# A change to a kernel

A Trainium2 kernel in raw Bass. Each change is traced through the code before it is run; then its result is given, and at the end why.

## The inputs

From the reference program:

~~~python
kernel_name = 'mk_recurrent_d2_jaxref_r8_09d4a2'
~~~

The reference program's inputs, by name, type and shape:

~~~text
L0_attn_x: float32 [1, 1024, 256]
L0_attn_wq: float32 [256, 16, 128]
L0_attn_wk: float32 [256, 16, 128]
L0_attn_wv: float32 [256, 16, 128]
L0_attn_wo: float32 [16, 128, 256]
L0_attn_q_scale: float32 [128]
L0_attn_k_scale: float32 [128]
L0_ffn_router_w: float32 [32, 256]
L0_ffn_e_bias: float32 [32]
L0_ffn_W_gate: float32 [32, 256, 128]
L0_ffn_W_up: float32 [32, 256, 128]
L0_ffn_W_down: float32 [32, 128, 256]
L0_ffn_shared_gate: float32 [256, 256]
L0_ffn_shared_up: float32 [256, 256]
L0_ffn_shared_down: float32 [256, 256]
L1_attn_Wq: float32 [256, 128]
L1_attn_Wk: float32 [256, 128]
L1_attn_Wkg1: float32 [256, 16]
L1_attn_Wkg2: float32 [16, 128]
L1_attn_bkg2: float32 [128]
L1_attn_Wv: float32 [256, 256]
L1_attn_Wg: float32 [256, 256]
L1_attn_bg: float32 [256]
L1_attn_Wo: float32 [256, 256]
L1_attn_ln1_w: float32 [256]
L1_attn_ln2_w: float32 [256]
L1_attn_W1: float32 [256, 704]
L1_attn_W3: float32 [256, 704]
L1_attn_W2: float32 [704, 256]
L1_ffn_router_w: float32 [256, 64]
L1_ffn_router_bias: float32 [64]
L1_ffn_wg: float32 [64, 256, 64]
L1_ffn_wu: float32 [64, 256, 64]
L1_ffn_wd: float32 [64, 64, 256]
L1_ffn_swg: float32 [2, 256, 256]
L1_ffn_swu: float32 [2, 256, 256]
L1_ffn_swd: float32 [2, 256, 256]
~~~

## The kernel

This version passes the check below. Parts that the changes do not touch are left out, as marked.

~~~python
import concourse.bass as bass
import numpy as np
from concourse import mybir
from contextlib import ExitStack
F32 = mybir.dt.float32
F16 = mybir.dt.float16
I32 = mybir.dt.int32
U32 = mybir.dt.uint32
ALU = mybir.AluOpType
ACT = mybir.ActivationFunctionType
AX = mybir.AxisListType
P = 128
# ... lines 13 to 16 left out
HALF = 512
# ... lines 18 to 21 left out
WSCALE = 64.0
E0, NG0, GE0, TKG0, K0, I0 = 32, 8, 4, 3, 4, 128
CAP = int(np.ceil(1.25 * T / E0))
# ... lines 25 to 31 left out
HID = 704
# ... lines 33 to 95 left out
def layer_norm(nc, env, tag, x, xn, xnT, interleaved=False, loads=None, side=None, stats=None,
               squares=None):
    sem, ident, psum = env["sem"], env["ident"], env["psum"]
    with ExitStack() as local:
# ... lines 100 to 109 left out
        with nc.Block() as block:
# ... lines 111 to 133 left out
            def _(act):
                act.wait_ge(var_ready, 1)
                act.activation(std[:, :], var[:, :], ACT.Sqrt).then_inc(std_ready, 1)
                for n in range(NT):
                    act.wait_ge(xT_ready, n + 1)
                    act.activation(xnT[:, :, n * P:(n + 1) * P],
                                   psum[:, n % 2, 0:D].rearrange("p (c t) -> p c t", c=DC),
                                   ACT.Copy).then_inc(evac_done, 1)
# ... lines 142 to 163 left out
def route0(nc, env, router_w, e_bias):
    sem, psum, ident = env["sem"], env["psum"], env["ident"]
# ... lines 166 to 168 left out
    with ExitStack() as local:
        def tmp(name, shape, dt=F32):
# ... lines 171 to 184 left out
        sg, up = tmp("sg", [P, 2, HALF]), tmp("up", [P, 2, HALF])
        w3_loaded = [sem(f"r0_w3_{i}") for i in range(3)]
        wT_ready, wT_done, gu_ready, silu_done, up_done, h_ready = (sem("r0_" + s) for s in ("wT", "wTd", "gu", "si", "up", "h"))
# ... lines 188 to 204 left out
        with nc.Block() as block:
# ... lines 206 to 213 left out
            def _(pe):
# ... lines 215 to 232 left out
                def shared_gate_up(step):
                    t, ic = step // IC, step % IC
                    if step >= 2:
                        pe.wait_ge(up_done, step - 1)
# ... lines 237 to 251 left out
                pe.wait_ge(up_done, 2 * IC)
# ... lines 253 to 272 left out
            def _(act):
                act.wait_ge(rwT_ready, 1)
                act.activation(rwT[:, :, :], turned, ACT.Copy).then_inc(rwT_done, 1)
                act.wait_ge(logits_ready, 1)
                act.activation(prob[:, :, :], logits, ACT.Sigmoid).then_inc(prob_ready, 1)
                for i in range(3):
                    act.wait_ge(wT_ready, i + 1)
                    act.activation(w3T[i][:, :, :], psum[:, i, :].rearrange("p (c x) -> p c x", c=2),
                                   ACT.Copy).then_inc(wT_done, 1)
                def weights_high(e):
                    act.wait_ge(env["expert_loaded"][e], 48)
                    act.activation(w_h[e][:, :, :], wf[e][:, :, :], ACT.Copy, scale=WSCALE).then_inc(w_high, 1)
                    act.wait_ge(w_high, 2 * e + 1)
                    act.activation(wf[e][:, :, :], wf[e][:, :, :], ACT.Copy, scale=WSCALE).then_inc(w_high, 1)
                for step in range(2 * IC):
                    act.wait_ge(gu_ready, step + 1)
                    if step >= 2:
                        act.wait_ge(h_ready, step - 1)
                    bank = 2 * (step % 2)
                    act.activation(sg[:, step % 2, :], psum[:, bank, :], ACT.Silu).then_inc(silu_done, 1)
                    act.activation(up[:, step % 2, :], psum[:, bank + 1, :], ACT.Copy).then_inc(up_done, 1)
# ... lines 294 to 296 left out
                for c in range(DC):
                    for k, (at, size) in enumerate(cuts):
                        bank = c * len(cuts) + k
                        act.wait_ge(gathered, bank + 1)
                        act.activation(xg_h[:, c, at:at + size], psum[:, bank, 0:size], ACT.Copy).then_inc(xg_done, 1)
            @block.gpsimd
            def _(pool):
                def weights_low(e):
                    pool.wait_ge(w_high, 2 * e + 2)
                    pool.tensor_tensor(w_l[e][:, :, :], wf[e][:, :, :], w_h[e][:, :, :], ALU.subtract).then_inc(w_ready, 1)
# ... lines 307 to 309 left out
                pool.tensor_tensor(xn_l[:, :, :], xn[:, :, :], xn_h[:, :, :], ALU.subtract).then_inc(xn_split, 1)
                for step in range(2 * IC):
                    t, ic = step // IC, step % IC
                    pool.wait_ge(silu_done, step + 1)
                    pool.wait_ge(up_done, step + 1)
                    pool.tensor_tensor(hT[:, ic, t * HALF:(t + 1) * HALF], up[:, step % 2, :], sg[:, step % 2, :],
                                       ALU.mult).then_inc(h_ready, 1)
# ... lines 317 to 374 left out
def experts0(nc, env):
    sem, psum, xg_h, xg_l, yT, wf, loaded = (env[k] for k in ("sem", "psum", "xg_h", "xg_l", "yT", "wf", "expert_loaded"))
    w_h, w_l, w_ready, xnT = (env[k] for k in ("w_h", "w_l", "w_ready", "xnT"))
    with ExitStack() as local:
        def tmp(name, shape, dt=F32):
            return local.enter_context(nc.sbuf_tensor("e0_" + name, shape, dt))
        BANKS = 4
        sg, hf = ([tmp(f"{n}{b}", [P, CAP]) for b in range(BANKS)] for n in ("sg", "hf"))
        h_h, h_l = ([tmp(f"{n}{b}", [P, CAP], F16) for b in range(BANKS)] for n in ("hh", "hl"))
        wh_ready, gu_ready, silu_done, h_ready, hh_ready, hl_ready, y_ready, y_done, x_high = (
# ... lines 385 to 394 left out
        with nc.Block() as block:
# ... lines 396 to 402 left out
            def _(pe):
                def gate_up(i, b):
                    pe.wait_ge(w_ready, EB * i + b + 1)
                    slots = bass.ds((EB * i + b) * CAP, CAP)
                    for j in range(2):
                        out = psum[:, b % BANKS, j * CAP:(j + 1) * CAP]
                        for c in range(DC):
                            wh, wl = w_h[b][:, DC * j + c, :], w_l[b][:, DC * j + c, :]
                            pe.matmul(out, wh, xg_h[:, c, slots], start=(c == 0), stop=False)
                            pe.matmul(out, wh, xg_l[:, c, slots], start=False, stop=False)
                            last = pe.matmul(out, wl, xg_h[:, c, slots], start=False, stop=(c == DC - 1))
                    last.then_inc(gu_ready, 1)
                def down(i, b):
                    pe.wait_ge(hl_ready, EB * i + b + 1)
# ... lines 417 to 426 left out
            def _(act):
                def silu(i, b):
                    act.wait_ge(gu_ready, EB * i + b + 1)
                    act.activation(sg[b % BANKS][:, :], psum[:, b % BANKS, 0:CAP], ACT.Silu,
                                   scale=1.0 / WSCALE).then_inc(silu_done, 1)
                def hidden_high(i, b):
                    act.wait_ge(h_ready, EB * i + b + 1)
                    act.activation(h_h[b % BANKS][:, :], hf[b % BANKS][:, :], ACT.Copy).then_inc(hh_ready, 1)
                def next_high(i, b):
                    act.wait_ge(y_ready, EB * i + b + 1)
                    act.wait_ge(loaded[b], 48 * i + 96)
                    act.activation(w_h[b][:, :, :], wf[b][:, :, :], ACT.Copy, scale=WSCALE).then_inc(wh_ready, 1)
                rounds(act, (0, silu, False), (3, next_high, True), (0, hidden_high, False))
            @block.vector
            def _(dve):
                def hidden(i, b):
                    dve.wait_ge(silu_done, EB * i + b + 1)
                    dve.scalar_tensor_tensor(hf[b % BANKS][:, :], psum[:, b % BANKS, CAP:2 * CAP], 1.0 / WSCALE,
                                             sg[b % BANKS][:, :], ALU.mult, ALU.mult).then_inc(h_ready, 1)
                def hidden_low(i, b):
                    dve.wait_ge(hh_ready, EB * i + b + 1)
                    dve.tensor_tensor(h_l[b % BANKS][:, :], hf[b % BANKS][:, :], h_h[b % BANKS][:, :],
                                      ALU.subtract).then_inc(hl_ready, 1)
                def outputs(i, b):
                    dve.wait_ge(y_ready, EB * i + b + 1)
                    dve.tensor_scalar(yT[:, :, bass.ds((EB * i + b) * CAP, CAP)],
                                      psum[:, BANKS + b % BANKS, 0:DC * CAP].rearrange("p (c s) -> p c s", c=DC),
                                      1.0 / WSCALE, None, ALU.mult).then_inc(y_done, 1)
                def next_low(i, b):
                    dve.wait_ge(wh_ready, EB * i + b + 1)
                    dve.scalar_tensor_tensor(w_l[b][:, :, :], wf[b][:, :, :], WSCALE, w_h[b][:, :, :],
                                             ALU.mult, ALU.subtract).then_inc(w_ready, 1)
                rounds(dve, (0, hidden, False), (3, next_low, True), (0, hidden_low, False), (3, outputs, False))
            @block.gpsimd
            def _(pool):
                high, low = env["xT_h"], env["xT_l"]
                pool.tensor_copy(high[:, :, :], xnT[:, :, :]).then_inc(x_high, 1)
                pool.wait_ge(x_high, 1)
                pool.tensor_tensor(low[:, :, :], xnT[:, :, :], high[:, :, :], ALU.subtract)
def combine0(nc, env):
    sem, psum, ident, ident16 = (env[k] for k in ("sem", "psum", "ident", "ident16"))
    member, yT, w_slot, gate0, hT, w3T = (env[k] for k in ("member", "yT", "w_slot", "gate0", "shared_hT", "shared_wT"))
    IC = IS // P
    with ExitStack() as local:
        def tmp(name, shape, dt=F32):
# ... lines 472 to 477 left out
        with nc.Block() as block:
# ... lines 479 to 528 left out
            def _(dve):
                for s in range(ST):
# ... lines 531 to 534 left out
                    dve.scalar_tensor_tensor(yw_l[:, s, :], psum[:, s % 2, 0:D], w_slot[:, s:s + 1], yw_h[:, s, :],
                                             ALU.mult, ALU.subtract).then_inc(yl_done, 1)
# ... lines 537 to 541 left out
        def tmp(name, shape, dt=F32):
# ... lines 543 to 565 left out
class HeadWeights:
# ... lines 567 to 578 left out
    def split(self, pool, t, b, loads):
        pool.wait_ge(self.w_loaded[b], 48 * loads)
        lift = self.lifts[:, 0:1].to_broadcast([P, DC * 3 * HD])
        flat, high, low = (x[b][:, :, :, :].rearrange("p c j d -> p (c j d)") for x in (self.wf, self.w_h, self.w_l))
        pool.tensor_tensor(high, flat, lift, ALU.mult).then_inc(self.w_high, 1)
# ... lines 584 to 586 left out
        pool.tensor_tensor(low, flat, high, ALU.subtract).then_inc(self.w_ready, 1)
# ... lines 588 to 590 left out
    def split_first(self, pool):
        pool.memset(self.lifts[:, 0:1], WSCALE).then_inc(self.lifts_ready, 1)
        pool.memset(self.lifts[:, 1:2], 1.0 / WSCALE).then_inc(self.lifts_ready, 1)
# ... lines 594 to 596 left out
class SplitWeights:
# ... lines 598 to 602 left out
    def __init__(self, nc, env, w, tmp):
# ... lines 604 to 611 left out
        self.high, self.scaled, self.ready = (sem("e1_" + s) for s in ("ph", "pc", "pr"))
# ... lines 613 to 663 left out
    def split(self, pool, k, b, uses):
        whole = self.wf[b][:, :]
        lift = self.lift.to_broadcast([P, self.WIDTH])
        high, low = self.halves[b][:, 0, :], self.halves[b][:, 1, :]
# ... lines 668 to 670 left out
        pool.tensor_tensor(high, whole, lift, ALU.mult).then_inc(self.high, 1)
        pool.wait_ge(self.high, k + 1)
        pool.tensor_tensor(whole, whole, lift, ALU.mult).then_inc(self.scaled, 1)
        pool.wait_ge(self.scaled, k + 1)
        pool.tensor_tensor(low, whole, high, ALU.subtract).then_inc(self.ready, 1)
# ... lines 676 to 697 left out
def attention0(nc, env, w):
    sem, psum, ident = env["sem"], env["psum"], env["ident"]
# ... lines 700 to 706 left out
    VB = 3
# ... lines 708 to 710 left out
    S_BANK, O_BANK, RING = 0, 6, (4, 5, 7)
# ... lines 712 to 748 left out
    with ExitStack() as local:
        def tmp(name, shape, dt=F32):
# ... lines 751 to 795 left out
        def high_outputs(act, t, g):
            act.wait_ge(of_ready, 2 * t + g + 1)
            act.activation(oT_h[:, bass.ds(t, 1), g * HALF:(g + 1) * HALF].rearrange("p o q -> p (o q)"), of[g][:, :],
                           ACT.Copy).then_inc(o_high, 1)
# ... lines 800 to 805 left out
        def low_outputs(dve, t, g):
            dve.wait_ge(o_high, 2 * t + g + 1)
            low, high = (x[:, bass.ds(t, 1), g * HALF:(g + 1) * HALF].rearrange("p o q -> p (o q)") for x in (oT_l, oT_h))
            dve.tensor_tensor(low, of[g][:, :], high, ALU.subtract).then_inc(o_low, 1)
# ... lines 810 to 819 left out
        with nc.Block() as block:
# ... lines 821 to 894 left out
            def _(pe):
                def wait_bank(t, unit):
                    mine, place = units(t), units(t).index(unit)
                    if place >= len(RING):
                        user = mine[place - len(RING)]
                        high, low = first_unit(t) + place - len(RING) + 1, first_low(t) + lows(mine[:place - len(RING) + 1])
                    else:
# ... lines 902 to 905 left out
                        user, high, low = past[at], first_unit(t) + place - len(RING) + 1, first_low(t) - lows(past[at + 1:])
                    if has_low(user):
                        pe.wait_ge(low_done, low)
                    else:
                        pe.wait_ge(high_done, high)
# ... lines 911 to 997 left out
            def _(act):
                def side(t, unit, r):
# ... lines 1000 to 1005 left out
                    if kind == "qk":
# ... lines 1007 to 1010 left out
                        act.activation(qk[:, two, :, :].rearrange("p n j d -> p (n j d)"), bank, ACT.Copy).then_inc(high_done, 1)
                    elif kind == "turn":
# ... lines 1013 to 1016 left out
                        act.activation(qkT_h[b][:, j, cols], bank, ACT.Copy, scale=qk_scale[:, j:j + 1]).then_inc(high_done, 1)
                    else:
# ... lines 1019 to 1021 left out
                        act.activation(v_h[v % VB][:, 4 * g:4 * g + 4, :].rearrange("p n d -> p (n d)"), bank, ACT.Copy,
                                       scale=1.0 / WSCALE).then_inc(high_done, 1)
# ... lines 1024 to 1032 left out
                def tile(t, m, h, r):
# ... lines 1034 to 1037 left out
                    act.activation(pT[g][:, 0, 4 * h:4 * h + 4, (m % 4) * P:(m % 4 + 1) * P],
                                   bank_of(r, unit).rearrange("p (k q) -> p k q", k=4), ACT.Copy, scale=PROB).then_inc(high_done, 1)
# ... lines 1040 to 1058 left out
            def _(dve):
# ... lines 1060 to 1069 left out
                def side(t, unit, r):
# ... lines 1071 to 1075 left out
                    if kind == "turn":
                        _, j, half = SIDE[s]
                        at = (slice(None), j, slice(half * HALF, (half + 1) * HALF))
                        dve.scalar_tensor_tensor(qkT_l[b][at], bank, qk_scale[:, j:j + 1], qkT_h[b][at],
                                                 ALU.mult, ALU.subtract).then_inc(low_done, 1)
                    else:
                        g = SIDE[s][1]
                        low, high = (x[v % VB][:, 4 * g:4 * g + 4, :].rearrange("p n d -> p (n d)") for x in (v_l, v_h))
                        dve.scalar_tensor_tensor(low, bank, 1.0 / WSCALE, high, ALU.mult, ALU.subtract).then_inc(low_done, 1)
# ... lines 1085 to 1090 left out
                def tile(t, m, h, r):
                    unit, g = ("tile", m, h), m // 4
                    dve.wait_ge(high_done, unit_count(t, unit))
                    high, low = (pT[g][:, part, 4 * h:4 * h + 4, (m % 4) * P:(m % 4 + 1) * P] for part in range(2))
                    dve.scalar_tensor_tensor(low, bank_of(r, unit).rearrange("p (k q) -> p k q", k=4), PROB, high,
                                             ALU.mult, ALU.subtract).then_inc(low_done, 1)
# ... lines 1097 to 1136 left out
class Router1:
    def __init__(self, nc, env, w, keep):
        sem, self.psum = env["sem"], env["psum"]
# ... lines 1140 to 1158 left out
    def work_buffers(self, tmp, xnT):
        self.xnT = xnT
        self.rw, self.bias = tmp("rw", [P, DC, E1]), tmp("bias", [P, E1])
        self.es, self.er = (tmp(n, [P, NT, E1 + 8]) for n in ("r1_es", "r1_er"))
        self.best, self.named = tmp("best", [P, NT, 8]), tmp("named", [P, NT, 8])
        self.shifted, self.top = tmp("shifted", [P, NT, E1]), tmp("top", [P, NT])
        self.sel16 = tmp("sel16", [P, NT, E1], F16)
        self.ones16, self.upper16 = tmp("ones16", [P, P], F16), tmp("upper16", [P, P], F16)
        self.ones, self.experts, self.row = tmp("ones", [P, E1]), tmp("experts", [OVER, E1]), tmp("row", [1, P])
        self.rank, self.reach = tmp("rank", [OVER, 1]), tmp("reach", [OVER, 1])
        self.upto = tmp("upto", [P, E1])
        self.extra, self.extra_upto, self.extra_before = (tmp(n, [P, E1]) for n in ("extra", "extra_upto", "extra_before"))
        self.mine, self.part = (tmp(n, [OVER, E1]) for n in ("mine", "part"))
        self.found = tmp("found", [OVER, 2])
# ... lines 1173 to 1237 left out
    def find_windows(self, dve):
        chain, some = self.chain, slice(0, OVER)
        start1 = self.start1[some, :]
        extra, extra_upto, before, mine, part = (
            x[:, :] for x in (self.extra, self.extra_upto, self.extra_before, self.mine, self.part))
# ... lines 1243 to 1247 left out
        chain(dve.tensor_tensor(before, extra_upto, extra, ALU.subtract))
        chain(dve.scalar_tensor_tensor(self.later[:, :], before, float(P), self.main_place[:, :], ALU.mult, ALU.subtract))
        extra_upto, before = self.extra_upto[some, :], self.extra_before[some, :]
# ... lines 1251 to 1260 left out
    def place_outputs(self, dve, chain, late, part):
        key, out_key, sel = self.key[:, :, :], self.out_key[:, :, :], self.sel[:, :, :]
        if part == 0:
            chain(dve.tensor_tensor(out_key, key, bcast(self.start1[:, :], 1, NT), ALU.subtract))
            chain(dve.tensor_scalar(late, out_key, float(P), None, ALU.is_ge))
            chain(dve.tensor_scalar(self.later[:, :], self.later[:, :], 1.0 - P, None, ALU.add))
        elif part == 1:
            chain(dve.tensor_tensor(late, late, bcast(self.later[:, :], 1, NT), ALU.mult))
            chain(dve.tensor_tensor(out_key, out_key, bcast(self.main_place[:, :], 1, NT), ALU.add))
        elif part == 2:
# ... lines 1271 to 1288 left out
class Shared1:
    QUARTERS = SH1 // P
    def __init__(self, nc, env, w, keep):
        sem = env["sem"]
        self.psum, self.xT_h, self.xT_l = env["psum"], env["xT_h"], env["xT_l"]
        self.source = env["split_rest"][:, :, SplitWeights.SHARED:]
        self.weights = keep("s1_w", [P, 2, self.QUARTERS, 3 * DC, P], F16)
# ... lines 1296 to 1315 stand in the diff
                pe.matmul(out, wh, self.xT_l[:, c, cols], start=False, stop=False)
# ... lines 1317 to 1338 stand in the diff
            pe.wait_ge(self.y_done, n - 3)
        half, cols = n // 4, slice((n % 4) * P, (n % 4 + 1) * P)
        out = self.psum[:, 4 + n % 4, 0:D]
        for q in range(self.QUARTERS):
            hh, hl = self.h_h[2 * q + half][:, cols], self.h_l[2 * q + half][:, cols]
# ... lines 1344 to 1346 left out
            last = pe.matmul(out, hh, wl, start=False, stop=(q == self.QUARTERS - 1))
        last.then_inc(self.y_ready, 1)
    def down_done(self, act, n, out):
        act.wait_ge(self.y_ready, n + 1)
        act.activation(out[:, n, :], self.psum[:, 4 + n % 4, 0:D], ACT.Copy, scale=1.0 / WSCALE).then_inc(self.y_done, 1)
class Blocks1:
    PAIRS = WINDOWS // 2
    EXTRA = OVER // 2
    WEIGHTS, ROWS, HIDDEN = 6, 4, 3
    def __init__(self, nc, env, router, xTs, weights, results):
        self.psum, self.table, self.xTs = env["psum"], router.table, xTs
# ... lines 1358 to 1364 left out
        (self.x_pool, self.x_dve, self.gu_ready, self.silu_ready, self.h_ready, self.hh_ready, self.hl_ready, self.y_ready,
# ... lines 1366 to 1369 left out
        self.sg, self.hf = ([weights(f"e1_{n}{b}", [P, P]) for b in range(self.HIDDEN)] for n in ("sg", "hf"))
        self.h_h, self.h_l = ([results(f"e1_{n}{b}", [P, P], F16) for b in range(self.HIDDEN)] for n in ("hh", "hl"))
# ... lines 1372 to 1408 left out
    def gate_up(self, pe, q):
        b, x, out = q % self.WEIGHTS, q % self.ROWS, self.gate_bank(q)
        pe.wait_ge(self.loaded[b], self.loads(q))
        pe.wait_ge(self.x_pool, q + 1)
        pe.wait_ge(self.x_dve, q + 1)
        if q >= 2:
            pe.wait_ge(self.h_ready, q - 1)
        for j in range(2):
            for c in range(DC):
                for part, (high_low, x_part) in enumerate(((0, 0), (0, 1), (1, 0))):
                    for e in range(2):
                        last = pe.matmul(out[self.rows_of(e), j * P:(j + 1) * P], self.gu[b][:, e, high_low, j, c, :],
                                         self.xw[x][:, e, x_part * DC + c, :], start=(c == 0 and part == 0),
                                         stop=(c == DC - 1 and part == 2))
        last.then_inc(self.gu_ready, 1)
    def down(self, pe, q):
        b, k = q % self.WEIGHTS, q % self.HIDDEN
        pe.wait_ge(self.hl_ready, q + 1)
        if q:
            pe.wait_ge(self.y_done, q)
        for part, (hidden, high_low) in enumerate(((self.h_h, 0), (self.h_h, 1), (self.h_l, 0))):
# ... lines 1430 to 1434 left out
    def silu(self, act, q):
        k = q % self.HIDDEN
        act.wait_ge(self.gu_ready, q + 1)
        if q >= self.HIDDEN:
            act.wait_ge(self.h_ready, q - self.HIDDEN + 1)
        act.activation(self.sg[k][:, :], self.gate_bank(q)[:, 0:P], ACT.Silu, scale=1.0 / WSCALE).then_inc(self.silu_ready, 1)
    def outputs(self, act, q):
# ... lines 1442 to 1447 left out
        act.activation(dst, self.psum[:, 2:4, 0:D], ACT.Copy, scale=1.0 / WSCALE).then_inc(self.y_done, 1)
# ... lines 1449 to 1460 left out
    def hidden(self, dve, q):
# ... lines 1462 to 1465 left out
        dve.scalar_tensor_tensor(self.hf[k][:, :], self.gate_bank(q)[:, P:2 * P], 1.0 / WSCALE, self.sg[k][:, :],
                                 ALU.mult, ALU.mult).then_inc(self.h_ready, 1)
        dve.wait_ge(self.h_ready, q + 1)
        dve.tensor_copy(self.h_h[k][:, :], self.hf[k][:, :]).then_inc(self.hh_ready, 1)
        dve.wait_ge(self.hh_ready, q + 1)
        dve.tensor_tensor(self.h_l[k][:, :], self.hf[k][:, :], self.h_h[k][:, :], ALU.subtract).then_inc(self.hl_ready, 1)
def gated_linear_attention(nc, env, w, out):
    sem, psum, ident, ident16, x = env["sem"], env["psum"], env["ident"], env["ident16"], env["x"]
# ... lines 1474 to 1479 left out
    def shelf(start, end):
        place = [int(start * 1024)]
        def put(name, shape, dt=F32):
            here, size = place[0], int(np.prod(shape[1:])) * SIZE[dt]
            place[0] = here + -(-size // 32) * 32
            assert place[0] <= end * 1024, (name, place[0])
            return nc.alloc_sbuf_tensor_at("g_" + name, shape, dt, offset=here)
        return put
    keep = shelf(194, 208)
# ... lines 1489 to 1494 left out
    masks_at = shelf(165, 171)
    fill_head_masks = head_masks(nc, env, lambda name, shape, dt: masks_at(name, shape, dt))
    spread, gather_h = env["spread"], env["gather_h"]
    weights_at = shelf(171, 182)
# ... lines 1499 to 1502 left out
    router.work_buffers(shelf(182, 194), xnT)
    first_at = shelf(208, 214)
# ... lines 1505 to 1511 left out
    kv, state, qs = ([at(57 + 8 * i + 4 * b, f"{n}{b}", [P, T]) for b in range(2)] for i, n in enumerate(("kv", "state", "qs")))
    silu_g, o, oT = at(81, "silu_g", [P, NT, D]), at(89, "o", [P, NT, D]), at(97, "oT", [P, 2, T])
    shared = Shared1(nc, env, w, shelf(105, 117))
    s1, mix = at(117, "s1", [P, NT, D]), at(125, "mix", [P, NT, D])
    xTs = at(25, "xTs", [P, 2 * DC, SLOTS1 + P], F16)
# ... lines 1517 to 1523 stand in the diff
    yg = at(25, "yg", [P, NT, K1, D])
    late_at = shelf(141, 175)
    hT_h, hT_l = (late_at("m_" + n, [P, FT, T], F16) for n in ("hTh", "hTl"))
    sg, hf = (late_at("m_" + n, [P, 2, HALF]) for n in ("sg", "hf"))
    prod = [late_at(f"m_prod{b}", [P, D]) for b in range(2)]
# ... lines 1529 to 1546 left out
    v_spread, kv_ready, st_ready, qs_ready, o_step, oT_done = (sem("g2_" + s) for s in ("v", "kv", "st", "qs", "o", "oT"))
# ... lines 1548 to 1564 left out
    with nc.Block() as block:
# ... lines 1566 to 1585 left out
        def _(pool):
# ... lines 1587 to 1593 left out
            for n in range(NT):
                high, low = (xhl[:, n, i * D:(i + 1) * D].rearrange("p (c q) -> p c q", c=DC) for i in range(2))
# ... lines 1596 to 1599 left out
                pool.tensor_copy(high, whole).then_inc(x_high, 1)
                pool.wait_ge(x_high, n + 1)
                pool.tensor_tensor(low, whole, high, ALU.subtract).then_inc(xhl_ready, 1)
# ... lines 1603 to 1607 left out
        def _(pe):
# ... lines 1609 to 1651 left out
            def spread_values(s):
                cv, dd = s // 8, s % 8
# ... lines 1654 to 1677 left out
            def gathered_step(s):
                cv, dd = s // 8, s % 8
# ... lines 1680 to 1684 left out
                for half in range(2):
                    last = pe.matmul(psum[:, 4 + 2 * cv + half, :], gather_h[:, dd, :],
                                     qs[s % 2][:, half * HALF:(half + 1) * HALF], start=(dd == 0), stop=(dd == 7))
# ... lines 1688 to 1716 left out
            for half in range(2):
                last = pe.matmul(psum[:, half, :], wg2[:, :], mid[:, half * HALF:(half + 1) * HALF], start=True, stop=True)
# ... lines 1719 to 1725 left out
            for s in range(STEPS):
                if s + 2 < STEPS:
                    spread_values(s + 2)
                if s == 2:
                    pe.wait_ge(router.table_ready, 3)
                    values(1, 6)
# ... lines 1732 to 1737 stand in the diff
                act.wait_ge(ms_done, n + 1)
                act.activation(inv[:, n:n + 1], ms[:, n:n + 1], ACT.Sqrt).then_inc(rt_done, 1)
            def turned(n):
                bank, cols = 4 + n % 2, slice(n * P, (n + 1) * P)
                src = psum[:, bank, 0:D].rearrange("p (c t) -> p c t", c=DC)
# ... lines 1743 to 1745 left out
                act.activation(env["xT_h"][:, :, cols], src, ACT.Copy).then_inc(xT_high, 1)
                act.activation(xnT[:, :, cols], src, ACT.Copy).then_inc(xnT_done, 1)
            def scaled(n):
                act.wait_ge(t_ready, 2 * n + 2)
                for c in range(DC):
                    last = act.activation(xT[:, c, n * P:(n + 1) * P], psum[:, scaled_bank(n), c * P:(c + 1) * P], ACT.Copy,
                                          scale=ln[:, 0, c:c + 1])
# ... lines 1753 to 1771 left out
            act.activation(mid[:, :], psum[0:G1, 0:2, :].rearrange("p a b -> p (a b)"), ACT.Copy).then_inc(mid_done, 1)
            act.wait_ge(q_ready, 1)
            act.activation(qT[:, :], two(2), ACT.Copy).then_inc(qk_done, 1)
# ... lines 1775 to 1778 left out
            act.activation(kT[:, :], two(4), ACT.Copy, scale=float(GV) ** -0.5).then_inc(qk_done, 1)
            router.exponentials(act)
            chain(act.activation(e[:, :], e[:, :], ACT.Exp, scale=-1.0))
            chain(act.activation(e[:, :], e[:, :], ACT.Ln, bias=1.0))
            act.wait_ge(v_ready, 1)
            act.activation(v_h[:, 0, :], two(2), ACT.Copy).then_inc(vh_done, 1)
            act.wait_ge(dve_done, 1)
            chain(act.activation(dec[:, :], z[:, :], ACT.Exp, scale=1.0 / GATE_NORM))
            act.wait_ge(v_ready, 2)
            act.activation(v_h[:, 1, :], two(6), ACT.Copy).then_inc(vh_done, 1)
            for g in range(NT // 2):
                act.wait_ge(g_ready, g + 1)
                act.activation(silu_g[:, 2 * g:2 * g + 2, :], psum[:, 6 + g % 2, :].rearrange("p (n d) -> p n d", n=2), ACT.Silu)\
                   .then_inc(g_done, 1)
# ... lines 1793 to 1798 stand in the diff
                cols = slice(n * P, (n + 1) * P)
                dve.wait_ge(xT_high, n + 1)
                dve.wait_ge(xnT_done, n + 1)
                dve.tensor_tensor(env["xT_l"][:, :, cols], psum[:, 4 + n % 2, 0:D].rearrange("p (c t) -> p c t", c=DC),
                                  env["xT_h"][:, :, cols], ALU.subtract).then_inc(xT_low, 1)
            def gate(n):
# ... lines 1805 to 1807 left out
                dve.scalar_tensor_tensor(gated[n % 2][:, :], psum[:, n % 4, 0:D], 1.0 / WSCALE, gate0[:, n, :],
# ... lines 1809 to 1819 left out
            def normed(n):
# ... lines 1821 to 1824 left out
                dve.tensor_scalar(xn[:, n, :], x[:, n, :], mv[:, n, 0:1], ln_inv[:, one],
                                  ALU.subtract, ALU.mult).then_inc(xn_ready, 1)
# ... lines 1827 to 1838 left out
            def values_low(cv, bank):
                dve.wait_ge(vh_done, cv + 1)
                dve.tensor_tensor(v_l[:, cv, :], two(bank), v_h[:, cv, :], ALU.subtract).then_inc(v_free, 1)
            for n in range(NT + 2):
                if n == LATE_HALF:
                    last_low(dve)
                if n < NT:
                    gate(n)
# ... lines 1847 to 1859 left out
            dve.scalar_tensor_tensor(z[:, :], z[:, :], 0.0, e[:, :], ALU.min, ALU.subtract).then_inc(dve_done, 1)
# ... lines 1861 to 1893 left out
    PAIRS, SHARED_HALVES = blocks.PAIRS, 2 * shared.QUARTERS
# ... lines 1895 to 1907 left out
    with nc.Block() as block:
        @block.vector
        def _(dve):
# ... lines 1911 to 1926 left out
            def side(q):
# ... lines 1928 to 1943 left out
                elif 8 <= q < 12:
                    router.place_outputs(dve, chain, equal[:, :, :], q - 8)
                elif 13 <= q < 15:
                    router.mix(dve, chain, q - 13)
                elif 15 <= q < 15 + K1:
                    router.share_out(dve, chain, equal[:, :, :], share, q - 15)
                elif PRODUCT + 1 <= q < PRODUCT + 1 + NT // 2:
                    for n in range(2 * (q - PRODUCT - 1), 2 * (q - PRODUCT)):
                        add_residual(n)
                elif q == DOWN + 3:
                    dve.wait_ge(squares_done[1], NT)
                    dve.tensor_scalar(ms[:, :], ms[:, :], 1.0 / D, RMS_EPS1, ALU.mult, ALU.add).then_inc(ms2_done, 1)
                elif q == DOWN + 5:
# ... lines 1957 to 1959 left out
                elif DOWN + 5 < q < TURN2:
                    for n in range(NT * (q - DOWN - 6) // 3, NT * (q - DOWN - 5) // 3):
                        normed(n)
                elif TURN2 + 1 <= q < TURN2 + 1 + NT:
# ... lines 1964 to 1969 left out
            for q in range(PAIRS):
                blocks.hidden(dve, q)
# ... lines 1972 to 1976 left out
        def _(sp):
# ... lines 1978 to 1983 left out
            for q in range((ROW_BLOCKS - ROW_BUFFERS) // 2, PAIRS):
# ... lines 1985 to 1987 left out
                if q == MLP_AT:
                    sp.wait_ge(y_ready, NT)
                    sp.wait_ge(shared.hl_ready, SHARED_HALVES)
                    sp.wait_ge(dve_done, counts["shares"])
                    sp.dma_start(mlp[:, :, :], env["split_rest"][:, :, SplitWeights.W1:SplitWeights.SHARED]).then_inc(mlp_loaded, 16)
        @block.gpsimd
        def _(pool):
            pool.memset(xTs[:, :, SLOTS1:], 0.0).then_inc(tail_done, 1)
            wait_sorted(pool)
            for q in range(PAIRS):
                blocks.copy_rows(pool, q, 0, blocks.x_pool)
                k, odd = (q - 6) // 2, q % 2
                if 0 <= k < SHARED_HALVES:
                    if odd:
                        shared.low(pool, k)
                    else:
                        shared.hidden(pool, k)
        @block.scalar
        def _(act):
            def out_turned(n):
                act.wait_ge(t3_ready, n + 1)
                act.activation(o[:, n, :].rearrange("p (h c d) -> p c d h", c=2, d=8),
                               psum[:, 4 + n % 2, 0:D].rearrange("p (c d h) -> p c d h", c=2, d=8), ACT.Copy).then_inc(o_done, 1)
            def turned(i):
# ... lines 2012 to 2014 left out
            def gated_turned(n):
                act.wait_ge(t_ready, n + 1)
                act.activation(ogT[:, :, tokens_of(n)], psum[:, 4 + n % 4, 0:D].rearrange("p (c t) -> p c t", c=DC),
                               ACT.Copy).then_inc(evac, 1)
            def high(n):
                act.wait_ge(t2_ready, n + 1)
                for c in range(DC):
                    last = act.activation(x2T_h[:, c, tokens_of(n)], psum[:, 4 + n % 4, c * P:(c + 1) * P], ACT.Copy,
# ... lines 2023 to 2030 stand in the diff
                    act.wait_ge(dve_done, 3)
                    act.activation(big[:, :, :], oh, ACT.Square).then_inc(sq_done, 1)
                if q == 5:
                    act.wait_ge(dve_done, 5)
                    act.activation(std[:, :], var[:, :], ACT.Sqrt).then_inc(rt_done, 1)
                if TURN_OUT + 1 <= q < TURN_OUT + 1 + NT // 2:
                    for n in range(2 * (q - TURN_OUT - 1), 2 * (q - TURN_OUT)):
# ... lines 2038 to 2042 left out
                if DOWN + 1 <= q < DOWN + 1 + NT:
                    shared.down_done(act, q - DOWN - 1, mix)
# ... lines 2045 to 2049 left out
                if TURN2 + 1 <= q < TURN2 + 1 + NT:
                    high(q - TURN2 - 1)
# ... lines 2052 to 2054 left out
            for q in range(2):
                blocks.silu(act, q)
            for q in range(PAIRS):
                if q + 2 < PAIRS:
                    blocks.silu(act, q + 2)
# ... lines 2060 to 2065 left out
        def _(pe):
            def turn_state(n):
                if n >= 2:
                    pe.wait_ge(o_done, n - 1)
                for cv in range(2):
                    last = pe.transpose(psum[:, 4 + n % 2, cv * P:(cv + 1) * P], oT[:, cv, tokens_of(n)], ident[:, :])
# ... lines 2072 to 2097 left out
            def turn_normed(n):
                pe.wait_ge(x2r_ready, n + 1)
                if n >= 4:
                    pe.wait_ge(x2_low, n - 3)
                for c in range(DC):
# ... lines 2103 to 2115 stand in the diff
                        pe.wait_ge(shared.up_done, SHARED_HALVES)
                    for n in range(2 * (q - TURN_OUT), 2 * (q - TURN_OUT) + 2):
                        turn_gated(n)
                if PRODUCT <= q < DOWN:
                    if q == PRODUCT:
# ... lines 2121 to 2123 left out
                if DOWN <= q < DOWN + NT:
                    if q == DOWN:
                        pe.wait_ge(s_done, NT)
                    shared.down(pe, q - DOWN)
                if TURN2 <= q < TURN2 + NT:
# ... lines 2129 to 2134 stand in the diff
                turn_rows(2 * n + 1)
            for q in range(2):
                blocks.gate_up(pe, q)
            for q in range(PAIRS):
                if q + 2 < PAIRS:
                    blocks.gate_up(pe, q + 2)
# ... lines 2141 to 2150 left out
    gu_ready, silu_done, h_ready, hh_ready, hl_ready, y_ready, y_done = (
        sem("m1_" + s) for s in ("gu", "si", "h", "hh", "hl", "y", "yd"))
    with nc.Block() as block:
# ... lines 2154 to 2168 left out
        def _(pe):
            def weights_of(part):
                whole, up, down = mlp[:, part, :], DC * HID, 2 * DC * HID
                return (whole[:, 0:up].rearrange("p (c n) -> p c n", c=DC), whole[:, up:down].rearrange("p (c n) -> p c n", c=DC),
# ... lines 2173 to 2175 left out
            for s, (f, half) in enumerate(steps):
                rows = min(P, HID - f * P)
                if s >= 2:
                    pe.wait_ge(h_ready, s - 1)
                hidden, cols = slice(f * P, f * P + rows), slice(half * HALF, (half + 1) * HALF)
                for j, (wh, wl) in enumerate(((w1_h, w1_l), (w3_h, w3_l))):
                    out = psum[0:rows, 2 * (s % 2) + j, :]
                    for c in range(DC):
                        pe.matmul(out, wh[:, c, hidden], x2T_h[:, c, cols], start=(c == 0), stop=False)
                        pe.matmul(out, wh[:, c, hidden], x2T_l[:, c, cols], start=False, stop=False)
                        last = pe.matmul(out, wl[:, c, hidden], x2T_h[:, c, cols], start=False, stop=(c == DC - 1))
                last.then_inc(gu_ready, 1)
            pe.wait_ge(hl_ready, len(steps) - 1)
            for n in range(NT):
                if n == NT // 2:
                    pe.wait_ge(hl_ready, len(steps))
# ... lines 2192 to 2202 left out
        def _(act):
            def silu(s, rows):
                act.wait_ge(gu_ready, s + 1)
                if s >= 2:
                    act.wait_ge(h_ready, s - 1)
                act.activation(sg[0:rows, s % 2, :], psum[0:rows, 2 * (s % 2), :], ACT.Silu,
                               scale=1.0 / WSCALE).then_inc(silu_done, 1)
            for s, (f, half) in enumerate(steps):
                rows = min(P, HID - f * P)
                silu(s, rows)
                act.wait_ge(h_ready, s + 1)
                act.activation(hT_h[0:rows, f, half * HALF:(half + 1) * HALF], hf[0:rows, s % 2, :],
                               ACT.Copy).then_inc(hh_ready, 1)
            act.wait_ge(mixed, NT * K1)
            for n in range(NT):
                act.activation(mix[:, n, :], mix[:, n, :], ACT.Silu).then_inc(gate_ready, 1)
        @block.vector
        def _(dve):
# ... lines 2221 to 2229 left out
            for s, (f, half) in enumerate(steps):
                rows, cols = min(P, HID - f * P), slice(half * HALF, (half + 1) * HALF)
                dve.wait_ge(silu_done, s + 1)
                if s >= 2:
                    dve.wait_ge(hl_ready, s - 1)
                dve.scalar_tensor_tensor(hf[0:rows, s % 2, :], psum[0:rows, 2 * (s % 2) + 1, :], 1.0 / WSCALE,
                                         sg[0:rows, s % 2, :], ALU.mult, ALU.mult).then_inc(h_ready, 1)
                dve.wait_ge(hh_ready, s + 1)
                dve.tensor_tensor(hT_l[0:rows, f, cols], hf[0:rows, s % 2, :], hT_h[0:rows, f, cols],
                                  ALU.subtract).then_inc(hl_ready, 1)
# ... lines 2240 to 2263 left out
def program(nc, w, out):
    with ExitStack() as ctx:
# ... lines 2266 to 2272 left out
        env["psum"] = ctx.enter_context(nc.psum_tensor("psum", [P, 8, HALF], F32))
# ... lines 2274 to 2284 left out
        with ExitStack() as layer0:
# ... lines 2286 to 2290 left out
            with ExitStack() as norm:
                env["xn"] = norm.enter_context(nc.sbuf_tensor("xn0", [P, NT, D], F32))
                env["xnT"] = xnT = norm.enter_context(nc.sbuf_tensor("xnT0", [P, DC, T], F32))
# ... lines 2294 to 2325 left out
~~~

## The check

Each version is built for the chip and then run in the instruction-level simulator with its race detector on. The run must end, and the outputs must be finite and agree with the reference within bounds. A version can fail by a data race, a semaphore race, a deadlock, NaN or inf, wrong values, a read of memory that it has not written, or a refusal by the build. The simulator fills memory that was never written with NaN and refuses most reads of bytes that still belong to an earlier tile.

## Change 1, to the kernel above

~~~diff
--- before.py
+++ after.py
@@ -1296,20 +1296,29 @@
         self.loaded = sem("s1_ld")
         (self.gu_ready, self.silu_done, self.up_done, self.h_ready, self.hh_ready, self.hl_ready, self.y_ready, self.y_done) = (
             sem("s1_" + s) for s in ("gu", "si", "up", "h", "hh", "hl", "y", "yd"))
-    def work_buffers(self, hidden, tmp):
+    def work_buffers(self, hidden, tmp, early):
+        self.early_sg, self.early_up = ([early(f"s1_e{n}{k}", [P, HALF]) for k in range(self.QUARTERS)] for n in ("sg", "up"))
         self.h_h, self.h_l = ([hidden(f"s1_h{x}{k}", [P, HALF], F16) for k in range(2 * self.QUARTERS)] for x in "hl")
         self.sg, self.up = ([tmp(f"s1_{n}{b}", [P, HALF]) for b in range(2)] for n in ("sg", "up"))
     def load(self, sp):
         sp.dma_start(self.weights[:, :, :, :, :].rearrange("p a q c f -> p a (q c f)"), self.source).then_inc(self.loaded, 16)
+    def early(self, k):
+        return k < len(self.early_sg)
+    def banks(self, k):
+        return 4 if self.early(k) else 4 + 2 * (k % 2)
+    def buffers(self, k):
+        return (self.early_sg[k], self.early_up[k]) if self.early(k) else (self.sg[k % 2], self.up[k % 2])
     def gate_up(self, pe, k):
         q, half = k // 2, k % 2
         if k == 0:
             pe.wait_ge(self.loaded, 16)
-        if k >= 2:
+        if self.early(k) and k:
+            pe.wait_ge(self.up_done, k)
+        elif k >= len(self.early_sg) + 2:
             pe.wait_ge(self.up_done, k - 1)
         cols = slice(half * HALF, (half + 1) * HALF)
         for j in range(2):
-            out = self.psum[:, 4 + 2 * half + j, :]
+            out = self.psum[:, self.banks(k) + j, :]
             for c in range(DC):
                 wh, wl = (self.weights[:, part, q, DC * j + c, :] for part in range(2))
                 pe.matmul(out, wh, self.xT_h[:, c, cols], start=(c == 0), stop=False)
@@ -1317,22 +1326,23 @@
                 last = pe.matmul(out, wl, self.xT_h[:, c, cols], start=False, stop=(c == DC - 1))
         last.then_inc(self.gu_ready, 1)
     def silu(self, act, k):
-        half = k % 2
+        gate, (sg, up) = self.banks(k), self.buffers(k)
         act.wait_ge(self.gu_ready, k + 1)
-        if k >= 2:
+        if k >= len(self.early_sg) + 2:
             act.wait_ge(self.hl_ready, k - 1)
-        act.activation(self.sg[half][:, :], self.psum[:, 4 + 2 * half, :], ACT.Silu, scale=1.0 / WSCALE).then_inc(self.silu_done, 1)
-        act.activation(self.up[half][:, :], self.psum[:, 5 + 2 * half, :], ACT.Copy, scale=1.0 / WSCALE).then_inc(self.up_done, 1)
+        act.activation(sg[:, :], self.psum[:, gate, :], ACT.Silu, scale=1.0 / WSCALE).then_inc(self.silu_done, 1)
+        act.activation(up[:, :], self.psum[:, gate + 1, :], ACT.Copy, scale=1.0 / WSCALE).then_inc(self.up_done, 1)
     def hidden(self, pool, k):
+        sg, up = self.buffers(k)
         pool.wait_ge(self.silu_done, k + 1)
         pool.wait_ge(self.up_done, k + 1)
-        pool.tensor_tensor(self.up[k % 2][:, :], self.sg[k % 2][:, :], self.up[k % 2][:, :], ALU.mult).then_inc(self.h_ready, 1)
+        pool.tensor_tensor(up[:, :], sg[:, :], up[:, :], ALU.mult).then_inc(self.h_ready, 1)
     def high(self, act, k):
         act.wait_ge(self.h_ready, k + 1)
-        act.activation(self.h_h[k][:, :], self.up[k % 2][:, :], ACT.Copy).then_inc(self.hh_ready, 1)
+        act.activation(self.h_h[k][:, :], self.buffers(k)[1][:, :], ACT.Copy).then_inc(self.hh_ready, 1)
     def low(self, pool, k):
         pool.wait_ge(self.hh_ready, k + 1)
-        pool.tensor_tensor(self.h_l[k][:, :], self.up[k % 2][:, :], self.h_h[k][:, :], ALU.subtract).then_inc(self.hl_ready, 1)
+        pool.tensor_tensor(self.h_l[k][:, :], self.buffers(k)[1][:, :], self.h_h[k][:, :], ALU.subtract).then_inc(self.hl_ready, 1)
     def down(self, pe, n):
         pe.wait_ge(self.hl_ready, 2 * self.QUARTERS)
         if n >= 4:
@@ -1517,7 +1527,8 @@
     ROW_BUFFERS = 8
     rows = [at(141 + 2 * b, f"rows{b}", [P, 2, 2 * D], F16) for b in range(ROW_BUFFERS)]
     ogT, equal, wo = at(66, "ogT", [P, DC, T]), at(74, "equal", [P, NT, E1]), at(76, "wo", [P, DC, D])
-    shared.work_buffers(shelf(141, 157), shelf(58, 66))
+    shared.work_buffers(shelf(141, 157), shelf(58, 66), shelf(117, 133))
+    EARLY = shared.QUARTERS
     x2r, x2T_h, x2T_l = at(97, "x2r", [P, NT, D]), at(81, "x2T_h", [P, DC, T], F16), at(85, "x2T_l", [P, DC, T], F16)
     blocks = Blocks1(nc, env, router, xTs, shelf(165, 194), shelf(208, 224))
     mlp = at(58, "mlp", [P, 2, SplitWeights.SHARED - SplitWeights.W1], F16)
@@ -1732,6 +1743,10 @@
                 if 4 <= s < 4 + NT // 2:
                     gates(s - 4)
                 gathered_step(s)
+                if s >= 9 and s % 2 and (s - 9) // 2 < EARLY:
+                    if s == 9:
+                        pe.wait_ge(oT_done, 1)
+                    shared.gate_up(pe, (s - 9) // 2)
         @block.scalar
         def _(act):
             def root(n):
@@ -1793,6 +1808,9 @@
             for cv in range(2):
                 act.wait_ge(o_step, 8 * (cv + 1))
                 act.activation(oT[:, cv, :], two(4 + 2 * cv), ACT.Copy).then_inc(oT_done, 1)
+                if cv == 0:
+                    for k in range(EARLY):
+                        shared.silu(act, k)
         @block.vector
         def _(dve):
             def low(n):
@@ -2023,8 +2041,8 @@
                                           scale=ln[:, 1, c:c + 1])
                 last.then_inc(x2_high, 1)
             def side(q):
-                if q % 2 and q // 2 < SHARED_HALVES:
-                    shared.silu(act, q // 2)
+                if q % 2 and q // 2 < SHARED_HALVES - EARLY:
+                    shared.silu(act, EARLY + q // 2)
                 if q % 2 == 0 and 0 <= q // 2 - 1 < SHARED_HALVES:
                     shared.high(act, q // 2 - 1)
                 if q == 3:
@@ -2103,13 +2121,13 @@
                     last = pe.transpose(psum[:, 4 + n % 4, c * P:(c + 1) * P], x2r[:, n, c * P:(c + 1) * P], ident[:, :])
                 last.then_inc(t2_ready, 1)
             def side(q):
-                if q % 2 == 0 and q // 2 < SHARED_HALVES:
+                if q % 2 == 0 and q // 2 < SHARED_HALVES - EARLY:
                     if q == 0:
                         pe.wait_ge(o_done, NT)
                     if q == 2:
                         pe.wait_ge(rows_act, ROW_BLOCKS // 2)
                         pe.wait_ge(rows_dve, ROW_BLOCKS // 2)
-                    shared.gate_up(pe, q // 2)
+                    shared.gate_up(pe, EARLY + q // 2)
                 if TURN_OUT <= q < PRODUCT:
                     if q == TURN_OUT:
                         pe.wait_ge(og_ready, 1)
@@ -2129,6 +2147,7 @@
                     if q == TURN2:
                         pe.wait_ge(shared.y_done, NT)
                     turn_normed(q - TURN2)
+            pe.wait_ge(shared.up_done, EARLY)
             for n in range(NT):
                 turn_state(n)
                 turn_rows(2 * n)
~~~

### Trace

1. The hunks, in order.
- `work_buffers(self, hidden, tmp, early)` adds `early_sg` and `early_up`, QUARTERS each, [P, HALF] F32. `early`, `banks` and `buffers` pick the PSUM banks and SBUF buffers for half k.
- `gate_up`: its banks come from `self.banks(k)`. The wait on `up_done` is k for early k > 0, and k - 1 from `len(self.early_sg) + 2` up.
- `silu`, `hidden`, `high` and `low` use `buffers(k)`. The wait on `hl_ready` in `silu` now starts at `len(self.early_sg) + 2`.
- The call adds `shelf(117, 133)` and sets `EARLY = shared.QUARTERS`.
- First block, PE: `gate_up` for early halves after `gathered_step(s)` at odd s >= 9, with a wait on `oT_done`.
- First block, ACT: `silu(act, k)` for the early halves between the two `oT` evacuations.
- Second block, ACT `side`: `silu(act, EARLY + q // 2)`; `high` is unchanged.
- Second block, PE `side`: `gate_up(pe, EARLY + q // 2)`, with a wait `up_done >= EARLY` before the turns.

2. The sizes. `kv` steps 4 KiB per [P, T] F32 buffer, so T = 1024. `silu_g` at 81 and `o` at 89 hold [P, NT, D] in 8 KiB, so with NT = 8, D = 256 and DC = 2. The shared weights [P, 2, QUARTERS, 6, 128] F16 take 3072 × QUARTERS bytes, and `shelf(105, 117)` has 12288, so QUARTERS can be at most 4. `h_h` and `h_l` take 4 × QUARTERS KiB of `shelf(141, 157)`, which is 16 KiB. QUARTERS = 4 fills both shelves exactly, so it is taken as 4, which gives EARLY = 4 and SHARED_HALVES = 8. The early buffers take 8 × 2048 = 16384 bytes, exactly `shelf(117, 133)`. The assert allows equality.

3. Names. Is there a clash between the method `early` and the parameter `early`? The parameter is local to `work_buffers`, and the attributes are `early_sg` and `early_up`, so `self.early(k)` still resolves to the method.

4. PE in the first block. s = 9, 11, 13, 15 call `gate_up` for k = 0, 1, 2, 3, all into banks 4 and 5. `gathered_step` for cv = 0 filled 4 and 5 at s = 0..7, and ACT reads them for `oT` with `.then_inc(oT_done, 1)`. `pe.wait_ge(oT_done, 1)` at s = 9 orders that read ahead of the new matmul. For k = 1, `up_done >= 1` says that the Copy of bank 5 finished. The Silu read of bank 4 precedes it on the same ACT queue, which the Trainium skill's PSUM page calls strict FIFO. At s >= 8 `gathered_step` uses banks 6 and 7, which are disjoint. The banks of `spread_values` are left out. The matmuls' new reads of `xT_h` and `xT_l` depend on waits earlier in this block, also mostly left out.

5. Does ACT in the first block cycle with PE? ACT waits `o_step >= 8`, copies, then `silu(0)` waits `gu_ready >= 1` from s = 9. PE at s = 11 waits `up_done >= 1`, given by `silu(0)`. `silu(3)` waits `gu_ready >= 4` from s = 15, which waits `up_done >= 3` from `silu(2)`. ACT then reaches cv = 1. Nothing printed in PE's steps 9..15 waits for `oT_done` 2, so this chain advances on the printed lines, provided that the load of the shared weights is issued in time. The place of `shared.load` is left out.

6. What else lives in 117..133? `s1` is at 117 and `mix` at 125. `mix` is written by `down_done`, after `down` has waited `hl_ready >= 2 * QUARTERS` = 8, so all early buffers are read by then. The writers of `s1` are left out.

7. PE in the second block. q = 0 gives k = 4 on banks 4 and 5, after `o_done >= NT`. q = 2 gives k = 5 on banks 6 and 7, after the rows waits. Neither needs a wait on `up_done` of its own, because `pe.wait_ge(shared.up_done, EARLY)` stands in front. q = 4 gives k = 6 with `up_done >= 5`, met when `silu(4)` ends. q = 6 gives k = 7 with `up_done >= 6`, met by `silu(5)`. PE asks only for silus two halves back.

8. ACT in the second block, where `silu` moved but `high` did not. The lines are `if q % 2 and q // 2 < SHARED_HALVES - EARLY: shared.silu(act, EARLY + q // 2)` and `if q % 2 == 0 and 0 <= q // 2 - 1 < SHARED_HALVES: shared.high(act, q // 2 - 1)`. Queue order:
- q = 1: `silu(4)`, no `hl_ready` wait.
- q = 2: `high(0)`.
- q = 3: `silu(5)`, no `hl_ready` wait.
- q = 4: `high(1)`.
- q = 5: `silu(6)`. Here 6 >= 4 + 2, so `act.wait_ge(self.hl_ready, k - 1)` asks for `hl_ready >= 5`.
- q = 6: `high(2)`; q = 8: `high(3)`; q = 10: `high(4)`.

9. Can `hl_ready` reach 5 while ACT sits at q = 5? Its only increments are in `low`, one per half, on Pool. Pool calls `low(k)` for k = 0, 1, 2 and so on, and `low(k)` waits `hh_ready >= k + 1`. `hh_ready` comes only from `high` on ACT. At q = 5 ACT has issued `high(0)` and `high(1)`, so `hh_ready` is at most 2. Pool finishes `low(0)` and `low(1)`, and `hl_ready` stops at 2. `low(2)` waits for `high(2)`, which is behind the wait on the same ACT queue. The fifth increment needs `high(4)` at q = 10.

10. Did the old schedule escape this? There `silu(k)` stood at q = 2k + 1 and asked for `low(k - 2)`, whose `high(k - 2)` stood at q = 2k - 2, earlier on the queue. Now `silu(6)` at q = 5 asks for the result of `high(4)` at q = 10, so the order has turned round. Lines 2060 to 2065, with the call of `side` and any shift of q, are left out. A constant shift does not alter the order of q = 5 before q = 10 in the ascending loop.

11. Does the result hang on QUARTERS? With 2, the second-block halves would be k = 2 and 3, and the wait would start at 4 and never occur. But QUARTERS = 2 would leave half of each shelf in step 2 empty, and the early steps s = 9..15 fit four trips in sixteen. Four stands.

12. Weighing. The wait in step 9 cannot be met on any schedule: ACT waits for Pool's `low(4)`, and Pool waits for ACT's later `high(2)`. The unseen users of 117..133 and the unseen load could give other faults, but only as possibilities. The first-block banks are closed by `pe.wait_ge(oT_done, 1)`. The forecast is that the run never ends, with ACT stuck at `silu(6)`.

Verdict before the run: it deadlocks (chance of passing: 4 in 100).

### Result

The version deadlocked.

~~~text
DeadlockException: Deadlock detected!
simulate(): machine quiescent with 47 timeline(s) still parked — deadlock:
  core 0 I-12244: parked on SemWait { wait: SyncWait { sync_type: semaphore, id: 104, ant_name: Some("g4_rt"), wait_mode: sem_ge_imm, wait_value: Some(1), wait_reg: None }, receive_overhead_ns: 7 }
  core 0 I-13427: parked on SemWait { wait: SyncWait { sync_type: semaphore, id: 182, ant_name: Some("e1_y"), wait_mode: sem_ge_imm, wait_value: Some(8), wait_reg: None }, receive_overhead_ns: 0 }
  core 0 I-14164: parked on SemWait { wait: SyncWait { sync_type: semaphore, id: 161, ant_name: Some("s1_hh"), wait_mode: sem_ge_imm, wait_value: Some(3), wait_reg: None }, receive_overhead_ns: 35 }
  core 0 I-14819: parked on SemWait { wait: SyncWait { sync_type: semaphore, id: 162, ant_name: Some("s1_hl"), wait_mode: sem_ge_imm, wait_value: Some(5), wait_reg: None }, receive_overhead_ns: 8 }
  core 0 I-15770: parked on SemWait { wait: SyncWait { sync_type: semaphore, id: 179, ant_name: Some("e1_h"), wait_mode: sem_ge_imm, wait_value: Some(8), wait_reg: None }, receive_overhead_ns: 29 }
[cut]
~~~

## Trying a fix

Steps 8 to 10 found this fault. `s1_hl` >= 5 is ACT's wait in `silu(6)`; `s1_hh` >= 3 is Pool's in `low(2)`. The printed part is cut. A repair must place `silu(6)` and `silu(7)` after `high(4)` and `high(5)` on ACT; their old places, q = 13 and 15, do so.

~~~diff
--- before.py
+++ after.py
@@ -2042,6 +2042,8 @@
                 last.then_inc(x2_high, 1)
             def side(q):
-                if q % 2 and q // 2 < SHARED_HALVES - EARLY:
+                if q % 2 and q // 2 < 2:
                     shared.silu(act, EARLY + q // 2)
+                if q % 2 and EARLY + 2 <= q // 2 < SHARED_HALVES:
+                    shared.silu(act, q // 2)
                 if q % 2 == 0 and 0 <= q // 2 - 1 < SHARED_HALVES:
                     shared.high(act, q // 2 - 1)
~~~

`silu(4)` and `silu(5)` stay at q = 1 and 3, so PE's waits for `up_done` 5 and 6 are met. `silu(6)` and `silu(7)` regain their former order against `high` and `low`. The printed wait for `SHARED_HALVES` still guards the banks before the turns, and its chain through `hl_ready` >= 6 covers the early buffers. The new risk is a fault that the deadlock hid, such as an unseen user of 117 to 133. That weighs moderately. Chance of passing: 84 in 100.

The patched version passed the check.

The pass confirms that restoring `silu(6)` and `silu(7)` to q = 13 and 15 cures the cycle with all waits kept; it was not run on a chip. Given up is their move to q = 5 and 7; `high`, `hidden` and `low` stay unadvanced. "A repair must place" is too strong: other buffers for half 6 and 7, with matching waits, would be another way. The `2` in the new conditions repeats the count of rotating buffers.

## Why change 1 failed

The deciding rule: an engine may not wait for a result that depends on a later instruction of its own queue. The ACT and Pool queues are strict FIFO by the Trainium skill's PSUM page, and in the code `hl_ready` rises only after `hh_ready`. A chip would hang too: these are real semaphore waits. The older kernel had `high(k - 2)` at q = 2k - 2, before `silu(k)` at q = 2k + 1.

The trace in hindsight. The forecast before the first run was right. Steps 8 to 10 decided it, and they hold. Steps 2 and 11 inferred QUARTERS = 4 from full shelves, and step 11 tested only 2 as the alternative; the message settles it, since the first guarded half is QUARTERS + 2 and waits for QUARTERS + 1 = 5. Step 10 rested on the left-out call of `side`. The doubts of steps 4 to 6, which rest partly on left-out lines, are settled for the simulator by the patched version, which keeps the first block's code and the early buffers.

To carry over. When one stage of a pipeline is moved against the others, list every stage in each engine's queue order and check that no wait needs, directly or through another engine, a stage that stands later on the same queue.
